# A change to a kernel

A Trainium2 kernel in raw Bass. Each change is traced through the code before it is run; then its result is given, and at the end why.

## The inputs

From the reference program:

~~~python
kernel_name = 'mk_conv_preact_d4_conv_nchw256_r2_007c32'
~~~

The reference program's inputs, by name, type and shape:

~~~text
x: float32 [2, 128, 48, 48]
L0_conv_pw_w: float32 [128, 128]
L0_conv_off_w: float32 [18, 128]
L0_conv_off_b: float32 [18]
L0_conv_dw_w: float32 [128, 3, 3]
L1_conv_w1: float32 [32, 128]
L1_conv_b1: float32 [32]
L1_conv_gamma: float32 [32]
L1_conv_beta: float32 [32]
L1_conv_w2: float32 [6272, 32]
L1_conv_b2: float32 [6272]
L2_conv_w_om: float32 [27, 128, 3, 3]
L2_conv_b_om: float32 [27]
L2_conv_w_dc: float32 [128, 128, 3, 3]
L2_conv_b_dc: float32 [128]
L3_conv_Wq: float32 [128, 128]
L3_conv_Wk: float32 [128, 128]
L3_conv_Wv: float32 [128, 128]
L3_conv_Wo: float32 [128, 128]
~~~

## The kernel

This version passes the check below. Parts that the changes do not touch are left out, as marked.

~~~python
from contextlib import ExitStack
import numpy as np
import concourse.bass as bass
from concourse import mybir
F32 = mybir.dt.float32
BF16 = mybir.dt.bfloat16
I32 = mybir.dt.int32
ALU = mybir.AluOpType
ACT = mybir.ActivationFunctionType
AX = mybir.AxisListType
B, C, H, W = 2, 128, 48, 48
S = H * W
N = B * S
GROUP = 4
ROWS = 8
CH = ROWS * W
NCH = S // CH
BANK = 512
K2 = 9
PW = 50
QT = 20
QN = QT * 128
GUARD = 64
TROWS = QN + GUARD
CORNERS = (0, 1, PW, PW + 1)
TILES = S // 128
SLOTS = 2
K7 = 7
TAPS = K7 * K7
# ... lines 30 to 37 stand in the diff
QC = CH
NQC = S // QC
CHUNKS = NH * NQC
PAIR = 2 * NQC
Q_PARTS = (0, 0, 0, 1, 1, 2)
K_PARTS = (0, 1, 2, 0, 1, 0)
KROWS = len(Q_PARTS) * HD
MROWS = 3
ERING = 4
class Chain:
    def __init__(self, eng, sem):
        self.eng, self.sem, self.count, self.base = eng, sem, 0, 0
    def link(self, ins):
        self.count += 1
        ins.then_inc(self.sem, 1)
        self.eng.wait_ge(self.sem, self.base + self.count)
def semaphores(ctx, nc, prefix, names):
    return {n: ctx.enter_context(nc.semaphore(f"{prefix}_{n}")) for n in names.split()}
GN_SEMS = "stats means var std norm gchain gst "
def norm_vector(nc, dve, s, t, write):
    chain = Chain(dve, s["gchain"])
    for b in range(B):
        for q in range(NCH):
            last = nc.vector.bn_stats(t["bst"][:, b, q, :], t["x"][:, b * S + q * CH:b * S + (q + 1) * CH])
    chain.link(last)
    for b in range(B):
        last = nc.vector.bn_aggr(t["mv"][:, b, :], t["bst"][:, b, :, :].rearrange("p q e -> p (q e)"))
    chain.link(last)
    chain.link(nc.vector.tensor_tensor(t["msq"][:, :], t["mv"][:, :, 0], t["mv"][:, :, 0], ALU.mult))
    nc.vector.tensor_tensor(t["mv"][:, :, 1], t["mv"][:, :, 1], t["msq"][:, :], ALU.add).then_inc(s["stats"], 1)
    dve.wait_ge(s["means"], 1)
    chain.link(nc.vector.tensor_copy(t["gm"][:, :, :].rearrange("p b e -> p (b e)"), t["ps"][:, 0, 0:2 * B]))
    chain.link(nc.vector.tensor_tensor(t["msq"][:, :], t["gm"][:, :, 0], t["gm"][:, :, 0], ALU.mult))
    nc.vector.tensor_tensor(t["var"][:, :], t["gm"][:, :, 1], t["msq"][:, :], ALU.subtract).then_inc(s["var"], 1)
    dve.wait_ge(s["std"], 1)
    chain.link(nc.vector.reciprocal(t["rstd"][:, :], t["std"][:, :]))
    for b in range(B):
        write(b, t["gm"][:, b, 0:1], t["rstd"][:, b:b + 1]).then_inc(s["norm"], 1)
def norm_tensor(nc, pe, s, t):
    pe.wait_ge(s["stats"], 1)
    nc.tensor.matmul(t["ps"][:, 0, 0:2 * B], t["gavg"][:, :], t["mv"][:, :, :].rearrange("p b e -> p (b e)"),
                     start=True, stop=True).then_inc(s["means"], 1)
def norm_scalar(nc, act, s, t):
    act.wait_ge(s["var"], 1)
    nc.scalar.activation(t["std"][:, :], t["var"][:, :], ACT.Sqrt, bias=t["eps"][:, 0:1]).then_inc(s["std"], 1)
def window(img, b, r, ky, kx):
    at = (ROWS * r + ky) * PW + kx
    return img[:, b, at:at + ROWS * PW].rearrange("p (r w) -> p r w", w=PW)[:, :, 0:W]
SAMPLE_SEMS = GN_SEMS + ("zeroed pw_mm image off_mm offs tok_mm tok ot_mm mask chain index table0 table1 "
                         "gap gaps copied gather0 gather1 first_corner summed turned_mm turned out_mm added diag passed")
def sampling_layer(nc, g, modulated):
    R = 27 if modulated else 18
    with ExitStack() as ctx:
        def sb(name, shape, dt=F32):
            return ctx.enter_context(nc.sbuf_tensor(f"l{2 * modulated}_{name}", shape, dt))
        s = semaphores(ctx, nc, f"l{2 * modulated}", SAMPLE_SEMS)
        t = g
        ps = g["ps"]
# ... lines 96 to 122 left out
        with nc.Block() as block:
            @block.gpsimd
            def _(pool):
                nc.gpsimd.memset(gap[:, :], 0.0).then_inc(s["gap"], 1)
                nc.gpsimd.memset(img[:, :, :], 0.0).then_inc(s["zeroed"], 1)
                def tile(b, i, slot):
                    pool.wait_ge(s["summed"], 3 * i + 3)
                    nc.gpsimd.tensor_copy(idx_s[:, slot, :], idx[:, bass.ds(i * K2, K2)])
                    nc.gpsimd.tensor_copy(wts_s[:, slot, :], wts[:, bass.ds(i * K2 * 4, K2 * 4)]) \
                        .then_inc(s["copied"], 1)
                    pool.wait_ge(s["copied"], i + 1)
                    pool.sem_inc(s["passed"], 1)
                    for k in range(K2):
                        nc.gpsimd.indirect_dma_start(
                            corner[:, slot, k, :], None, table[b],
                            bass.IndirectOffsetOnAxis(ap=idx_s[:, slot, k:k + 1], axis=0),
                        ).then_inc(gather[slot], 16)
                for b in range(B):
                    pool.wait_ge(filled[b], 16 * len(CORNERS))
                    pool.wait_ge(s["index"], b + 1)
                    with pool.Fori(b * TILES // 2, (b + 1) * TILES // 2) as turn:
                        for slot in range(SLOTS):
                            tile(b, turn * SLOTS + slot, slot)
            @block.sync
            def _(sp):
                sp.wait_ge(s["gap"], 1)
                for b in range(B):
                    sp.dma_start(table[b][0:GUARD, :], gap[:, :]).then_inc(s["gaps"], 16)
                    sp.dma_start(table[b][QN:TROWS, :], gap[:, :]).then_inc(s["gaps"], 16)
                sp.wait_ge(s["gaps"], 16 * 2 * B)
                for b in range(B):
                    sp.wait_ge(s["tok"], (b + 1) * QT // 4)
                    for j, d in enumerate(CORNERS):
                        lo = GUARD - d
                        sp.dma_start(table[b][lo:lo + QN, j * 128:(j + 1) * 128]
                                     .rearrange("(t p) c -> p t c", p=128),
                                     tok[:, b, :, :]).then_inc(filled[b], 16)
                for b in range(B):
                    sp.wait_ge(filled[b], 16 * len(CORNERS))
            @block.scalar
            def _(act):
                norm_scalar(nc, act, s, t)
                act.wait_ge(s["zeroed"], 1)
                for b in range(B):
                    if not modulated:
                        for r in range(NCH):
                            n = b * NCH + r
                            act.wait_ge(s["pw_mm"], n + 1)
                            nc.scalar.copy(window(img, b, r, 1, 1),
                                           ps[:, n % 2, 0:CH].rearrange("p (r w) -> p r w", w=W)) \
                                .then_inc(s["image"], 1)
                    for r in range(NCH):
                        n = b * NCH + r
                        act.wait_ge(s["off_mm"], n + 1)
                        nc.scalar.activation(offc[:, n * CH:(n + 1) * CH], ps[0:R, 2 + n % 2, 0:CH],
                                             ACT.Identity, bias=offb[:, 0:1]).then_inc(s["offs"], 1)
                    for q in range(QT // 4):
                        n = b * (QT // 4) + q
                        act.wait_ge(s["tok_mm"], n + 1)
                        nc.scalar.copy(tok[:, b, 4 * q:4 * q + 4, :].rearrange("p t c -> p (t c)"),
                                       ps[:, 4 + n % 2, :]).then_inc(s["tok"], 1)
                    if modulated:
                        act.wait_ge(s["ot_mm"], b + 1)
                        nc.scalar.activation(
                            mk[:, b, :].rearrange("p (t k) -> p t k", k=K2),
                            ps[:, 6 + b, 0:TILES * R].rearrange("p (t r) -> p t r", r=R)[:, :, 2 * K2:R],
                            ACT.Sigmoid).then_inc(s["mask"], 1)
                act.sem_inc(s["turned"], SLOTS)
                with act.Fori(0, B * TILES // 2) as turn:
                    for slot in range(SLOTS):
                        i = turn * SLOTS + slot
                        act.wait_ge(gather[slot], turn * (16 * K2) + 16 * K2)
                        act.wait_ge(s["turned_mm"], i + 1)
                        for k in range(K2):
                            last = nc.scalar.activation(samp[:, slot, k, :], corner[:, slot, k, 0:128],
                                                        ACT.Copy, scale=wts_s[:, slot, 4 * k:4 * k + 1])
                        last.then_inc(s["first_corner"], 1)
                    for slot in range(SLOTS):
                        i = turn * SLOTS + slot
                        act.wait_ge(s["turned_mm"], i + 1 + SLOTS)
                        act.wait_ge(s["out_mm"], i + 1)
                        nc.scalar.copy(turned[:, slot, :].rearrange("p (a n) -> p a n", a=3),
                                       ps[:, 3 * slot:3 * slot + 3, 0:CH]).then_inc(s["turned"], 1)
            @block.vector
            def _(dve):
                if modulated:
                    dve.wait_ge(s["zeroed"], 1)
# ... lines 210 to 221 left out
                        last = nc.vector.tensor_scalar(wk[:, k, :], g["ident"][:, :], g["dw"][:, k:k + 1], None,
                                                       ALU.mult)
                    last.then_inc(s["diag"], 1)
                chain = Chain(dve, s["chain"])
# ... lines 226 to 254 left out
                dve.sem_inc(s["summed"], 3 * SLOTS)
                dve.sem_inc(s["added"], SLOTS)
                with dve.Fori(0, B * TILES // 2) as turn:
                    for slot in range(SLOTS):
                        i = turn * SLOTS + slot
                        dve.wait_ge(s["first_corner"], i + 1)
                        for j in range(1, 4):
                            for k in range(K2):
                                last = nc.vector.scalar_tensor_tensor(
# ... lines 264 to 269 left out
                    for slot in range(SLOTS):
                        i = turn * SLOTS + slot
                        dve.wait_ge(s["out_mm"], i + 1 + SLOTS)
                        xt = g["x"][:, bass.ds(i * 128, 128)]
                        if modulated:
                            ins = nc.vector.scalar_tensor_tensor(xt, ps[:, 6 + slot, 0:128], g["b_dc"][:, 0:1], xt,
                                                                 ALU.add, ALU.add)
                        else:
                            ins = nc.vector.tensor_tensor(xt, ps[:, 6 + slot, 0:128], xt, ALU.add)
                        ins.then_inc(s["added"], 1)
            @block.tensor
            def _(pe):
                norm_tensor(nc, pe, s, t)
                for b in range(B):
                    pe.wait_ge(s["norm"], b + 1)
                    if not modulated:
# ... lines 286 to 291 left out
                        pe.wait_ge(s["image"], (b + 1) * NCH)
                    for r in range(NCH):
                        n = b * NCH + r
                        if n >= 2:
                            pe.wait_ge(s["offs"], n - 1)
                        if modulated:
                            for k in range(K2):
                                last = nc.tensor.matmul(ps[0:R, 2 + n % 2, 0:CH], offw[:, k, :],
                                                        window(img, b, r, k // 3, k % 3),
                                                        start=(k == 0), stop=(k == K2 - 1))
                        else:
                            last = nc.tensor.matmul(ps[0:R, 2 + n % 2, 0:CH], offw[:, :],
                                                    window(img, b, r, 1, 1), start=True, stop=True)
                        last.then_inc(s["off_mm"], 1)
                    for q in range(QT // 4):
# ... lines 307 to 309 left out
                        for j in range(4):
                            at = (4 * q + j) * 128
                            last = nc.tensor.transpose(ps[:, 4 + n % 2, j * 128:(j + 1) * 128],
                                                       img[:, b, at:at + 128], g["ident"][:, :])
                        last.then_inc(s["tok_mm"], 1)
                    pe.wait_ge(s["offs"], (b + 1) * NCH)
                    for i in range(TILES):
                        at = b * S + i * 128
                        last = nc.tensor.transpose(ps[:, 6 + b, i * R:(i + 1) * R], offc[:, at:at + 128],
                                                   g["ident"][0:R, 0:R])
# ... lines 320 to 324 left out
                pe.sem_inc(s["turned_mm"], SLOTS)
                pe.sem_inc(s["out_mm"], SLOTS)
                with pe.Fori(0, B * TILES // 2) as turn:
                    for slot in range(SLOTS):
                        i = turn * SLOTS + slot
                        pe.wait_ge(s["summed"], 3 * i + 3 * SLOTS + 3)
                        pe.wait_ge(s["turned"], i + 1)
                        for k in range(K2):
                            last = nc.tensor.transpose(ps[:, 3 * slot + k // 3, (k % 3) * 128:(k % 3 + 1) * 128],
                                                       samp[:, slot, k, :], g["ident"][:, :])
                        last.then_inc(s["turned_mm"], 1)
                        pe.wait_ge(s["turned"], i + 1 + SLOTS)
                        pe.wait_ge(s["added"], i + 1)
                        for k in range(K2):
                            last = nc.tensor.matmul(ps[:, 6 + slot, 0:128], wk[:, k, :],
# ... lines 340 to 354 stand in the diff
        rst = sb("rst", [RP, B * NCH * 6])
        rmv = sb("rmv", [RP, 2])
        rsd = sb("rsd", [RP, 1])
# ... lines 358 to 370 stand in the diff
                act.wait_ge(s["zeroed"], 1)
                for b in range(B):
                    act.wait_ge(s["norm"], b + 1)
                    nc.scalar.copy(pad[:, b, 3 * IW:3 * IW + H * IW].rearrange("p (r w) -> p r w", w=IW)[:, :, 3:3 + W],
                                   xg[:, b * S:(b + 1) * S].rearrange("p (r w) -> p r w", w=W)) \
                        .then_inc(s["padded"], 1)
                for n in range(B * NCH):
                    act.wait_ge(s["red_mm"], n + 1)
                    nc.scalar.activation(red[:, n * CH:(n + 1) * CH], ps[0:RP, n % 2, 0:CH], ACT.Identity,
                                         bias=g["b1"][:, 0:1]).then_inc(s["red"], 1)
# ... lines 381 to 396 stand in the diff
                    last = nc.vector.bn_stats(rst[:, n * 6:(n + 1) * 6], red[:, n * CH:(n + 1) * CH])
                chain.link(last)
                nc.vector.bn_aggr(rmv[:, :], rst[:, :]).then_inc(s["rvar"], 1)
                dve.wait_ge(s["rstd"], 1)
                chain.link(nc.vector.reciprocal(rrs[:, :], rsd[:, :]))
# ... lines 402 to 434 stand in the diff
                for n in range(B * NCH):
                    pe.wait_ge(s["norm"], n // NCH + 1)
                    if n >= 2:
                        pe.wait_ge(s["red"], n - 1)
# ... lines 439 to 470 stand in the diff
def attention_layer(nc, g, out):
    with ExitStack() as ctx:
        def sb(name, shape, dt=F32):
            return ctx.enter_context(nc.sbuf_tensor(f"l3_{name}", shape, dt))
        s = semaphores(ctx, nc, "l3", ATT_SEMS)
        ps = g["ps"]
        xg = sb("xg", [128, N])
        part = sb("part", [128, 2, 3, S], BF16)
        rest = sb("rest", [128, 2, CH])
        v_all = sb("v_all", [128, NH, KT, HD])
        v_s = sb("v_s", [128, 2, KT, 32])
        qs = sb("qs", [KROWS + MROWS, 2, S], BF16)
        ks = sb("ks", [KROWS + MROWS, 2, S], BF16)
        e = sb("e", [128, ERING, QC])
# ... lines 485 to 492 left out
        z_in = sb("z_in", [96, 2, 4, C])
        z_t = sb("z_t", [128, 2, CH])
# ... lines 495 to 498 left out
        with nc.Block() as block:
            @block.sync
            def _(sp):
                for b in range(B):
                    for side in range(2):
                        sp.wait_ge(s["split"], (2 * b + side + 1) * NCH)
                        for p in range(3):
                            r0 = (side * 3 + p) * B * 128 + b * 128
                            sp.dma_start(stack[r0:r0 + 128, :], part[:, side, p, :]).then_inc(s["stored"], 16)
                sp.wait_ge(s["stored"], 16 * 3 * 2 * B)
                def load(n, slot):
                    for side, (tile, parts) in enumerate(((qs, Q_PARTS), (ks, K_PARTS))):
                        for i, p in enumerate(parts):
                            sp.dma_start(tile[HD * i:HD * (i + 1), slot, :],
                                         stack[bass.ds(n * HD + (side * 3 + p) * B * 128, HD), :]) \
                                .then_inc(loaded[slot], 16)
                load(0, 0)
                load(1, 1)
                with sp.Fori(0, NH // 2 - 1) as m:
                    for slot in range(2):
                        sp.wait_ge(s["st_mm"], m * (2 * NQC * KT) + (slot + 1) * NQC * KT)
                        load(m * 2 + (2 + slot), slot)
                for c in range(B * NCH):
                    sp.wait_ge(s["z_added"], c + 1)
                    b, r = divmod(c, NCH)
                    sp.dma_start(out[b, :, r * CH:(r + 1) * CH], g["x"][:, c * CH:(c + 1) * CH]).then_inc(s["saved"], 16)
                sp.wait_ge(s["saved"], 16 * B * NCH)
            @block.gpsimd
            def _(pool):
                chain = Chain(pool, s["pchain"])
# ... lines 529 to 531 left out
                chain.link(nc.gpsimd.tensor_copy(identb[:, :], g["ident"][:, :]))
                nc.gpsimd.memset(v_s[:, :, :, HD:HD + 1], 1.0).then_inc(s["const"], 1)
                pool.wait_ge(s["v_all"], N // 128)
# ... lines 535 to 541 left out
                def split_max(ga, slot):
                    pool.wait_ge(s["negmax"], ga + 1)
                    pool.sem_inc(s["passed"], 1)
# ... lines 545 to 547 left out
                    pool.sem_inc(s["passed"], 1)
                    chain.link(nc.gpsimd.tensor_copy(n2, nr[:, slot, :]))
                    nc.gpsimd.tensor_tensor(n3, nr[:, slot, :], n2, ALU.subtract).then_inc(s["nsplit"], 1)
                split_max(0, 0)
                split_max(1, 1)
                def pair(m, last):
                    for j in range(PAIR):
                        gq = m * PAIR + j
                        if j % NQC == 1 and not (last and j > NQC):
                            n = m * 2 + j // NQC
                            pool.wait_ge(s["av_mm"], n * (NQC * KT) + ERING)
                            pool.sem_inc(s["passed"], 1)
# ... lines 560 to 581 left out
            def _(act):
# ... lines 583 to 600 left out
                act.sem_inc(s["exp"], ERING)
                act.sem_inc(s["o_sb"], 2)
# ... lines 603 to 606 left out
                def rows(gr, head_slot, c):
                    act.wait_ge(s["rows_mm"], gr + 1)
                    nc.scalar.copy(qs[KROWS:KROWS + MROWS, head_slot, c * QC:(c + 1) * QC],
                                   ps[KROWS:KROWS + MROWS, MISC, 0:QC]).then_inc(s["rows"], 1)
# ... lines 611 to 613 left out
                def pair(m, last):
                    for j in range(PAIR):
# ... lines 616 to 624 left out
                        nc.scalar.copy(o_s[:, j % 2, :], ps[:, AV + j % 2, 0:96]).then_inc(s["o_sb"], 1)
# ... lines 626 to 628 left out
                for c in range(B * NCH):
# ... lines 630 to 632 left out
                    nc.scalar.copy(z_t[:, c % 2, :], ps[:, c % 2, 0:CH]).then_inc(s["zt"], 1)
            @block.vector
            def _(dve):
# ... lines 636 to 639 left out
                for b in range(B):
                    for side in range(2):
                        for r in range(NCH):
# ... lines 643 to 645 left out
                            nc.vector.scalar_tensor_tensor(rest[:, n % 2, :], ps[:, n % 2, 0:CH],
                                                           HD ** -0.5 if side == 0 else 1.0, p0,
                                                           ALU.mult, ALU.subtract).then_inc(s["part2"], 1)
                            dve.wait_ge(s["part2"], 2 * n + 1)
                            nc.vector.tensor_copy(p1, rest[:, n % 2, :]).then_inc(s["part2"], 1)
                            dve.wait_ge(s["part2"], 2 * n + 2)
                            nc.vector.tensor_tensor(p2, rest[:, n % 2, :], p1, ALU.subtract).then_inc(s["split"], 1)
                dve.sem_inc(s["max"], 2)
                dve.sem_inc(s["out"], 1)
                def reduce(ga, slot, kt):
                    dve.wait_ge(s["a_mm"], ga * KT + kt + 1)
                    nc.vector.tensor_reduce(mx[:, slot, kt // NQC, kt % NQC:kt % NQC + 1],
                                            ps[:, AB + kt % 2, 0:CH], AX.X, ALU.max).then_inc(s["max"], 1)
# ... lines 659 to 665 left out
                def normalise(at, chunk):
                    dve.wait_ge(s["ot_mm"], at + 1)
                    o4 = ps[0:96, MISC, 0:128].rearrange("p (j d) -> p j d", d=32)
                    nc.vector.reciprocal(rec[:, :], o4[:, :, HD]).then_inc(s["ochain"], 1)
                    dve.wait_ge(s["ochain"], at + 1)
# ... lines 671 to 675 left out
                def pair(m, last):
# ... lines 677 to 689 left out
                for c in range(B * NCH):
                    dve.wait_ge(s["z_mm"], c + 1)
                    xt = g["x"][:, c * CH:(c + 1) * CH]
                    nc.vector.tensor_tensor(xt, ps[:, 2 + c % 2, 0:CH], xt, ALU.add).then_inc(s["z_added"], 1)
            @block.tensor
            def _(pe):
# ... lines 696 to 711 left out
                pe.wait_ge(s["part2"], 2 * 2 * B * NCH)
                pe.wait_ge(s["v_all"], N // 128)
                pe.wait_ge(s["const"], 1)
                pe.sem_inc(s["av_mm"], ERING)
# ... lines 716 to 726 left out
                def rows(gr, slot):
                    pe.wait_ge(s["nsplit"], gr + 1)
                    for i in range(3):
                        last = nc.tensor.matmul(ps[KROWS:KROWS + MROWS, MISC, i * 128:(i + 1) * 128],
                                                nsp[:, slot, i, :], identb[:, :], start=True, stop=True,
                                                tile_position=(0, KROWS))
                    last.then_inc(s["rows_mm"], 1)
# ... lines 734 to 738 left out
                pe.wait_ge(s["rows"], 1)
                for kt in range(2):
                    scores(kt, kt, 0, 0, kt)
                def pair(m, last):
                    for j in range(PAIR):
# ... lines 744 to 748 left out
                        for kt in range(KT):
                            if kt + 2 < KT:
                                scores(gq * KT + (kt + 2), (kt + 2) % 3, (j // NQC) % 2, j % NQC, kt + 2)
                            elif not end:
                                if kt + 2 == KT:
                                    pe.wait_ge(s["rows"], gq + 2)
                                scores(gq * KT + (kt + 2), (kt + 2) % 3, ((j + 1) // NQC) % 2, (j + 1) % NQC,
                                       kt + 2 - KT)
                            if not (last and j >= PAIR - 2):
                                head, c = divmod(j + 2, NQC)
# ... lines 759 to 768 left out
                            if kt == 5 and not end:
                                pe.wait_ge(s["out"], gq + 1)
                                rows(gq + 1, (j + 1) % 2)
                            if kt == 9:
                                if not end:
                                    pe.wait_ge(s["rows"], gq + 2)
                                turn_sums(gq, (j + 1) % 2)
                def turn_sums(at, slot):
                    pe.wait_ge(s["o_sb"], at + 2)
                    pe.wait_ge(s["out"], at + 1)
                    nc.tensor.transpose(ps[0:96, MISC, 0:128], o_s[:, slot, :], g["ident"][:, :]) \
                        .then_inc(s["ot_mm"], 1)
                with pe.Fori(0, NH // 2 - 1) as m:
                    pair(m, False)
                pair(NH // 2 - 1, True)
# ... lines 784 to 786 left out
                pe.wait_ge(s["o_sb"], CHUNKS + 2)
                for c in range(B * NCH):
                    b, r = divmod(c, NCH)
                    if c >= 2:
                        pe.wait_ge(s["zt"], c - 1)
                        pe.wait_ge(s["z_added"], c - 1)
                    pe.wait_ge(s["z_in"], c + 1)
                    for i in range(4):
                        last = nc.tensor.transpose(ps[:, c % 2, 96 * i:96 * (i + 1)], z_in[:, c % 2, i, :],
                                                   g["ident"][0:96, 0:96])
                    last.then_inc(s["zt_mm"], 1)
                    pe.wait_ge(s["zt"], c + 1)
                    nc.tensor.matmul(ps[:, 2 + c % 2, 0:CH], g["wo"][:, :], z_t[:, c % 2, :],
                                     start=True, stop=True).then_inc(s["z_mm"], 1)
# ... lines 801 to 811 stand in the diff
        for name, shape in (("bst", [128, B, NCH, 6]), ("mv", [128, B, 2]), ("msq", [128, B]), ("gm", [128, B, 2]),
                            ("var", [128, B]), ("std", [128, B]), ("rstd", [128, B]), ("eps", [128, 1])):
            g[name] = ctx.enter_context(nc.sbuf_tensor(f"n_{name}", shape, F32))
        g["x"] = ctx.enter_context(nc.sbuf_tensor("x_map", [128, N], F32))
        g["ps"] = ctx.enter_context(nc.psum_tensor("ps", [128, 8, BANK], F32))
        g["loaded"] = ctx.enter_context(nc.semaphore("inputs_loaded"))
        g["load_total"] = 16 * (B + len(CONSTS)) + 1
        with nc.Block() as block:
            @block.sync
            def _(sp):
                for b in range(B):
                    sp.dma_start(g["x"][:, b * S:(b + 1) * S], x[b, :, :]).then_inc(g["loaded"], 16)
                for name, shape in CONSTS:
                    sp.dma_start(g[name][:], consts[name]).then_inc(g["loaded"], 16)
                sp.wait_ge(g["loaded"], g["load_total"])
            @block.gpsimd
            def _(pool):
                nc.gpsimd.memset(g['eps'][:, :], 1e-5).then_inc(g["loaded"], 1)
# ... lines 830 to 836 stand in the diff
            attention_layer(nc, g, out)
def lay_out(i):
    f = np.float32
# ... lines 840 to 849 stand in the diff
        "base": base.reshape(128, -1).astype(f),
        "pw": i["L0_conv_pw_w"].T, "off_w": i["L0_conv_off_w"].T, "off_b": i["L0_conv_off_b"][:, None],
# ... lines 852 to 859 stand in the diff
        "wo": i["L3_conv_Wo"].T,
    }
def kernel(**inputs):
    import concourse.bacc as bacc
    from concourse.bass_utils import run_bass_kernel_spmd
    i = {k: np.asarray(v) for k, v in inputs.items()}
    arrays = {"x": i["x"].reshape(B, C, S)}
    arrays.update(lay_out(i))
    arrays = {k: np.ascontiguousarray(v) for k, v in arrays.items()}
    nc = bacc.Bacc("TRN2", target_bir_lowering=False, num_devices=1)
    aps = {k: nc.dram_tensor(f"in_{k}", v.shape, mybir.dt.from_np(v.dtype), kind="ExternalInput").ap()
           for k, v in arrays.items()}
    out = nc.dram_tensor("out", (B, C, S), F32, kind="ExternalOutput").ap()
    program(nc, aps["x"], aps, out)
    r = run_bass_kernel_spmd(nc, [{f"in_{k}": v for k, v in arrays.items()}], core_ids=[0])
    return r.results[0]["out"].reshape(B, C, H, W)
~~~

## The check

Each version is built for the chip and then run in the instruction-level simulator with its race detector on. The run must end, and the outputs must be finite and agree with the reference within bounds. A version can fail by a data race, a semaphore race, a deadlock, NaN or inf, wrong values, a read of memory that it has not written, or a refusal by the build. The simulator fills memory that was never written with NaN and refuses most reads of bytes that still belong to an earlier tile.

## Change 1, to the kernel above

~~~diff
--- before.py
+++ after.py
@@ -30,8 +30,8 @@
 RED = 32
 IW = W + K7 - 1
 IN = IW * IW
-TG = 3
-NTG = (TAPS + TG - 1) // TG
+RP = 3 * RED
+WQ = 4
 HEADS, HD = 8, 16
 NH = B * HEADS
 KT = S // 128
@@ -340,15 +340,14 @@
                                                     turned[:, slot, k * 128:(k + 1) * 128],
                                                     start=(k == 0), stop=(k == K2 - 1))
                         last.then_inc(s["out_mm"], 1)
-INV_SEMS = GN_SEMS + ("zeroed padded red_mm red rstats rvar rstd rnorm chain relu wgt_mm products acc_used "
-                      "acc_mm added pairs")
+INV_SEMS = GN_SEMS + ("zeroed ones padded red_mm red rstats rvar rstd rnorm chain relu first rest second prepared "
+                      "wgt_mm products dsum psum acc_mm added")
 def involution_layer(nc, g):
     with ExitStack() as ctx:
         def sb(name, shape, dt=F32):
             return ctx.enter_context(nc.sbuf_tensor(f"l1_{name}", shape, dt))
         s = semaphores(ctx, nc, "l1", INV_SEMS)
         ps = g["ps"]
-        RP = TG * RED
         xg = sb("xg", [128, N])
         pad = sb("pad", [128, B, IN])
         red = sb("red", [RP, N])
@@ -358,13 +357,35 @@
         rrs = sb("rrs", [RP, 1])
         scale = sb("scale", [RP, 1])
         shift = sb("shift", [RP, 1])
-        act_c = sb("act_c", [RP, CH])
-        prod = sb("prod", [128, 2, TG, CH])
-        ACC = 6
+        relu = sb("relu", [RP, 2, CH])
+        first = sb("first", [RP, 2, CH], BF16)
+        rest = sb("rest", [RP, 2, CH])
+        mov_a = sb("mov_a", [RP + 1, N], BF16)
+        mov_b = sb("mov_b", [RP + 2, N], BF16)
+        prod = sb("prod", [128, 2, K7, CH])
+        RING = K7
+        ACC = 7
+        PAIRS = B * NCH // 2
+        TP, RW = 2 * TAPS, 2 * K7
         with nc.Block() as block:
             @block.gpsimd
             def _(pool):
                 nc.gpsimd.memset(pad[:, :, :], 0.0).then_inc(s["zeroed"], 1)
+                with pool.Fori(0, PAIRS) as pair:
+                    for row in range(RW):
+                        q = row % 2
+                        def add(i, j):
+                            nc.gpsimd.tensor_tensor(prod[:, q, i, :], prod[:, q, i, :], prod[:, q, j, :],
+                                                    ALU.add).then_inc(s["psum"], 1)
+                        done = pair * TP + (row * K7 + RING)
+                        pool.wait_ge(s["products"], done + 2)
+                        add(0, 1)
+                        pool.wait_ge(s["products"], done + 4)
+                        add(2, 3)
+                        pool.wait_ge(s["psum"], pair * (4 * RW) + (4 * row + 2))
+                        add(0, 2)
+                        pool.wait_ge(s["dsum"], pair * RW + (row + 1))
+                        add(4, 6)
             @block.scalar
             def _(act):
                 norm_scalar(nc, act, s, g)
@@ -381,16 +402,29 @@
                 act.wait_ge(s["rvar"], 1)
                 nc.scalar.activation(rsd[:, :], rmv[:, 1:2], ACT.Sqrt, bias=g["eps"][0:RP, 0:1]).then_inc(s["rstd"], 1)
                 act.wait_ge(s["rnorm"], 1)
-                with act.Fori(0, B * NCH) as c:
-                    act.wait_ge(s["wgt_mm"], NTG * c + 1)
-                    nc.scalar.activation(act_c[:, :], red[:, bass.ds(c * CH, CH)], ACT.Relu,
-                                         bias=shift[:, 0:1], scale=scale[:, 0:1]).then_inc(s["relu"], 1)
+                for n in range(B * NCH + 1):
+                    if n < B * NCH:
+                        src = red[:, n * CH:(n + 1) * CH]
+                        if n >= 2:
+                            act.wait_ge(s["rest"], n - 1)
+                        nc.scalar.activation(relu[:, n % 2, :], src, ACT.Relu, bias=shift[:, 0:1],
+                                             scale=scale[:, 0:1])
+                        nc.scalar.activation(first[:, n % 2, :], src, ACT.Relu, bias=shift[:, 0:1],
+                                             scale=scale[:, 0:1]).then_inc(s["first"], 1)
+                    if n:
+                        m = n - 1
+                        act.wait_ge(s["rest"], m + 1)
+                        nc.scalar.copy(mov_b[RED:2 * RED, m * CH:(m + 1) * CH], rest[RED:2 * RED, m % 2, :])
+                        nc.scalar.copy(mov_a[2 * RED:RP, m * CH:(m + 1) * CH], rest[2 * RED:RP, m % 2, :]) \
+                            .then_inc(s["second"], 1)
             @block.vector
             def _(dve):
                 def write(b, mean, rstd):
                     return nc.vector.tensor_scalar(xg[:, b * S:(b + 1) * S], g["x"][:, b * S:(b + 1) * S],
                                                    mean, rstd, ALU.subtract, ALU.mult)
                 norm_vector(nc, dve, s, g, write)
+                nc.vector.memset(mov_a[RP:RP + 1, :], 1.0)
+                nc.vector.memset(mov_b[RP:RP + 2, :], 1.0).then_inc(s["ones"], 1)
                 chain = Chain(dve, s["chain"])
                 for n in range(B * NCH):
                     dve.wait_ge(s["red"], n + 1)
@@ -402,33 +436,58 @@
                 chain.link(nc.vector.tensor_tensor(scale[:, :], rrs[:, :], g["gamma"][:, :], ALU.mult))
                 chain.link(nc.vector.tensor_tensor(shift[:, :], rmv[:, 0:1], scale[:, :], ALU.mult))
                 nc.vector.tensor_tensor(shift[:, :], g["beta"][:, :], shift[:, :], ALU.subtract).then_inc(s["rnorm"], 1)
+                for n in range(B * NCH + 1):
+                    if n < B * NCH:
+                        at = slice(n * CH, (n + 1) * CH)
+                        dve.wait_ge(s["first"], n + 1)
+                        if n >= 2:
+                            dve.wait_ge(s["prepared"], n - 1)
+                        nc.vector.tensor_copy(mov_a[0:2 * RED, at], first[0:2 * RED, n % 2, :])
+                        nc.vector.tensor_copy(mov_b[0:RED, at], first[0:RED, n % 2, :])
+                        nc.vector.tensor_tensor(rest[:, n % 2, :], relu[:, n % 2, :], first[:, n % 2, :],
+                                                ALU.subtract).then_inc(s["rest"], 1)
+                    if n:
+                        m = n - 1
+                        at = slice(m * CH, (m + 1) * CH)
+                        dve.wait_ge(s["second"], m + 1)
+                        nc.vector.tensor_tensor(mov_b[2 * RED:RP, at], rest[2 * RED:RP, m % 2, :],
+                                                mov_a[2 * RED:RP, at], ALU.subtract).then_inc(s["prepared"], 1)
                 dve.wait_ge(s["padded"], B)
-                dve.sem_inc(s["products"], 2)
+                dve.sem_inc(s["products"], RING)
                 dve.sem_inc(s["added"], 1)
-                with dve.Fori(0, B) as b:
-                    with dve.Fori(0, NCH) as r:
-                        c = b * NCH + r
-                        for q in range(NTG):
-                            taps = range(TG * q, min(TG * q + TG, TAPS))
-                            dve.wait_ge(s["wgt_mm"], NTG * c + q + 2)
-                            dve.wait_ge(s["acc_used"], NTG * c + q + (2 if q == 0 else 1))
-                            for j, k in enumerate(taps):
-                                src = pad[:, :, :].rearrange("p b n -> p (b n)")[
-                                    :, bass.ds(b * IN + r * (ROWS * IW) + (k // K7) * IW, ROWS * IW)] \
-                                    .rearrange("p (r w) -> p r w", w=IW)[:, :, k % K7:k % K7 + W]
-                                last = nc.vector.scalar_tensor_tensor(
-                                    prod[:, q % 2, j, :].rearrange("p (r w) -> p r w", w=W),
-                                    ps[:, TG * (q % 2) + j, 0:CH].rearrange("p (r w) -> p r w", w=W),
-                                    g["b2"][:, k:k + 1], src, ALU.add, ALU.mult)
-                            if len(taps) == TG:
-                                last.then_inc(s["pairs"], 1)
-                                dve.wait_ge(s["pairs"], (NTG - 1) * c + q + 1)
-                                last = nc.vector.tensor_tensor(prod[:, q % 2, 0, :], prod[:, q % 2, 0, :],
-                                                               prod[:, q % 2, 1, :], ALU.add)
-                            last.then_inc(s["products"], 1)
-                        dve.wait_ge(s["acc_mm"], c + 1)
-                        xt = g["x"][:, bass.ds(c * CH, CH)]
-                        nc.vector.tensor_tensor(xt, ps[:, ACC, 0:CH], xt, ALU.add).then_inc(s["added"], 1)
+                flat = pad[:, :, :].rearrange("p b n -> p (b n)")
+                def into_x(c):
+                    xt = g["x"][:, bass.ds(c * CH, CH)]
+                    nc.vector.tensor_tensor(xt, ps[:, ACC, 0:CH], xt, ALU.add).then_inc(s["added"], 1)
+                def rows(pair, b, r2, first):
+                    for row in range(RW):
+                        half, ky = divmod(row, K7)
+                        dve.wait_ge(s["acc_mm"], pair * RW + (row + 1))
+                        for kx in range(K7):
+                            dve.wait_ge(s["wgt_mm"], pair * TP + (row * K7 + kx + 1))
+                            src = flat[:, bass.ds(b * IN + r2 * (2 * ROWS * IW) + (half * ROWS + ky) * IW,
+                                                  ROWS * IW)] \
+                                .rearrange("p (r w) -> p r w", w=IW)[:, :, kx:kx + W]
+                            nc.vector.tensor_tensor(
+                                prod[:, row % 2, kx, :].rearrange("p (r w) -> p r w", w=W),
+                                ps[:, kx, 0:CH].rearrange("p (r w) -> p r w", w=W), src, ALU.mult) \
+                                .then_inc(s["products"], 1)
+                        dve.wait_ge(s["products"], pair * TP + (row * K7 + K7 - 1 + RING))
+                        nc.vector.tensor_tensor(prod[:, row % 2, 4, :], prod[:, row % 2, 4, :],
+                                                prod[:, row % 2, 5, :], ALU.add).then_inc(s["dsum"], 1)
+                        if row == 1 and not first:
+                            dve.wait_ge(s["acc_mm"], pair * RW + 2)
+                            into_x(pair * 2 - 1)
+                        if row == K7 + 1:
+                            dve.wait_ge(s["acc_mm"], pair * RW + (K7 + 2))
+                            into_x(pair * 2)
+                rows(0, 0, 0, True)
+                with dve.Fori(1, NCH // 2) as r2:
+                    rows(r2, 0, r2, False)
+                with dve.Fori(0, NCH // 2) as r2:
+                    rows(r2 + NCH // 2, 1, r2, False)
+                dve.wait_ge(s["acc_mm"], PAIRS * RW + 2)
+                into_x(B * NCH - 1)
             @block.tensor
             def _(pe):
                 norm_tensor(nc, pe, s, g)
@@ -439,32 +498,37 @@
                     nc.tensor.matmul(ps[0:RP, n % 2, 0:CH], g["w1"][:, :], xg[:, n * CH:(n + 1) * CH],
                                      start=True, stop=True).then_inc(s["red_mm"], 1)
                 pe.wait_ge(s["red"], B * NCH)
-                pe.sem_inc(s["wgt_mm"], 1)
-                pe.sem_inc(s["acc_used"], 2)
-                with pe.Fori(0, B * NCH) as c:
-                    pe.wait_ge(s["relu"], c + 1)
-                    def weights(q):
-                        pe.wait_ge(s["products"], NTG * c + q + (2 if q == 0 else 1))
-                        for j, k in enumerate(range(TG * q, min(TG * q + TG, TAPS))):
-                            last = nc.tensor.matmul(ps[:, TG * (q % 2) + j, 0:CH], g["w2"][RED * j:RED * (j + 1), q, :],
-                                                    act_c[RED * j:RED * (j + 1), :], start=True, stop=True)
-                        last.then_inc(s["wgt_mm"], 1)
-                    def add(q):
-                        pe.wait_ge(s["products"], NTG * c + q + 3)
-                        if q == 0:
-                            pe.wait_ge(s["added"], c + 1)
-                        js = (0, 2) if TG * q + TG <= TAPS else (0,)
-                        for j in js:
-                            last = nc.tensor.matmul(ps[:, ACC, 0:CH], g["ident"][:, :], prod[:, q % 2, j, :],
-                                                    start=(q == 0 and j == 0), stop=(q == NTG - 1))
-                        last.then_inc(s["acc_used"], 1)
-                    for q in range(NTG):
-                        weights(q)
-                        if q:
-                            add(q - 1)
-                    add(NTG - 1)
-                    pe.wait_ge(s["acc_used"], NTG * c + NTG + 2)
-                    pe.sem_inc(s["acc_mm"], 1)
+                pe.wait_ge(s["ones"], 1)
+                pe.wait_ge(s["prepared"], B * NCH)
+                pe.sem_inc(s["acc_mm"], 2)
+                def weights(pair, row, kx):
+                    tap, k = row * K7 + kx, row * K7 % TAPS + kx
+                    at = bass.ds(pair * (2 * CH) + (row // K7) * CH, CH)
+                    pe.wait_ge(s["products"], pair * TP + (tap + 1))
+                    nc.tensor.matmul(ps[:, kx, 0:CH], g["wgt_a"][:, k * 128:(k + 1) * 128], mov_a[:, at],
+                                     start=True, stop=False)
+                    nc.tensor.matmul(ps[:, kx, 0:CH], g["wgt_b"][:, k * 128:(k + 1) * 128], mov_b[:, at],
+                                     start=False, stop=True).then_inc(s["wgt_mm"], 1)
+                def add(pair, row):
+                    pe.wait_ge(s["psum"], pair * (4 * RW) + (4 * row + 4))
+                    if row % K7 == 0:
+                        pe.wait_ge(s["added"], pair * 2 + (row // K7 + 1))
+                    for j in (0, 4):
+                        last = nc.tensor.matmul(ps[:, ACC, 0:CH], g["ident"][:, :], prod[:, row % 2, j, :],
+                                                start=(row % K7 == 0 and j == 0),
+                                                stop=(row % K7 == K7 - 1 and j == 4))
+                    last.then_inc(s["acc_mm"], 1)
+                def rows(pair, first):
+                    for row in range(RW):
+                        for kx in range(K7):
+                            weights(pair, row, kx)
+                            if kx == 1 and not (first and row < 2):
+                                add(pair, row - 2)
+                rows(0, True)
+                with pe.Fori(1, PAIRS) as pair:
+                    rows(pair, False)
+                add(PAIRS, -2)
+                add(PAIRS, -1)
 ATT_SEMS = GN_SEMS + ("const proj part1 part2 split v_mm v_all stored loaded0 loaded1 v_slot st_mm exp av_mm "
                       "a_mm max negmax nsplit rows_mm rows o_sb ot_mm ochain out z_in zt_mm zt z_mm z_added saved "
                       "pchain passed")
@@ -801,11 +865,45 @@
 CONSTS = [
     ("ident", [128, 128]), ("gavg", [128, 128]), ("base", [128, TILES * 2 * K2]),
     ("pw", [128, 128]), ("off_w", [128, 18]), ("off_b", [18, 1]), ("dw", [128, K2]),
-    ("w1", [128, TG * RED]), ("b1", [TG * RED, 1]), ("gamma", [TG * RED, 1]), ("beta", [TG * RED, 1]),
-    ("w2", [TG * RED, NTG, 128]), ("b2", [128, TAPS]),
+    ("w1", [128, RP]), ("b1", [RP, 1]), ("gamma", [RP, 1]), ("beta", [RP, 1]),
+    ("w2", [WQ * RED, TAPS * C // WQ]), ("b2", [TAPS, C]),
     ("w_om", [128, K2, 27]), ("b_om", [27, 1]), ("w_dc", [128, K2, 128]), ("b_dc", [128, 1]),
     ("wqk", [128, 2, 128]), ("wv", [128, 128]), ("wo", [128, 128]),
 ]
+def split_involution_weights(nc, g, ctx):
+    M = TAPS * C // WQ
+    g["wgt_a"] = ctx.enter_context(nc.sbuf_tensor("wgt_a", [RP + 1, TAPS * C], BF16))
+    g["wgt_b"] = ctx.enter_context(nc.sbuf_tensor("wgt_b", [RP + 2, TAPS * C], BF16))
+    with ExitStack() as tmp:
+        s = semaphores(tmp, nc, "ws", "chain stacked")
+        wp = [tmp.enter_context(nc.sbuf_tensor(f"wp{i}", [WQ * RED, M], BF16)) for i in range(3)]
+        bp = [tmp.enter_context(nc.sbuf_tensor(f"bp{i}", [TAPS, C], BF16)) for i in range(3)]
+        wr = tmp.enter_context(nc.sbuf_tensor("wr", [WQ * RED, M], F32))
+        br = tmp.enter_context(nc.sbuf_tensor("br", [TAPS, C], F32))
+        with nc.Block() as block:
+            @block.vector
+            def _(dve):
+                chain = Chain(dve, s["chain"])
+                for full, p, rest in ((g["w2"], wp, wr), (g["b2"], bp, br)):
+                    chain.link(nc.vector.tensor_copy(p[0][:, :], full[:, :]))
+                    chain.link(nc.vector.tensor_tensor(rest[:, :], full[:, :], p[0][:, :], ALU.subtract))
+                    chain.link(nc.vector.tensor_copy(p[1][:, :], rest[:, :]))
+                    chain.link(nc.vector.tensor_tensor(p[2][:, :], rest[:, :], p[1][:, :], ALU.subtract))
+            @block.sync
+            def _(sp):
+                sp.wait_ge(s["chain"], 8)
+                total = 0
+                for dst, parts in ((g["wgt_a"], (0, 1, 0)), (g["wgt_b"], (2, 1, 0))):
+                    for j, p in enumerate(parts):
+                        for q in range(WQ):
+                            sp.dma_start(dst[RED * j:RED * (j + 1), q * M:(q + 1) * M],
+                                         wp[p][RED * q:RED * (q + 1), :]).then_inc(s["stacked"], 16)
+                            total += 16
+                for dst, row, p in ((g["wgt_a"], RP, 0), (g["wgt_b"], RP, 1), (g["wgt_b"], RP + 1, 2)):
+                    sp.dma_start(dst[row:row + 1, :].rearrange("o (k c) -> o k c", c=C), bp[p][:, :])\
+                        .then_inc(s["stacked"], 16)
+                    total += 16
+                sp.wait_ge(s["stacked"], total)
 def program(nc, x, consts, out, layers=(0, 1, 2, 3)):
     with ExitStack() as ctx:
         g = {name: ctx.enter_context(nc.sbuf_tensor(f"c_{name}", shape, F32)) for name, shape in CONSTS}
@@ -830,7 +928,9 @@
         if 0 in layers:
             sampling_layer(nc, g, False)
         if 1 in layers:
-            involution_layer(nc, g)
+            with ExitStack() as held:
+                split_involution_weights(nc, g, held)
+                involution_layer(nc, g)
         if 2 in layers:
             sampling_layer(nc, g, True)
         if 3 in layers:
@@ -840,10 +940,9 @@
     pos = np.arange(S).reshape(TILES, 128).T
     tap = np.arange(K2)
     base = np.stack([pos[:, :, None] // W - 1 + tap // 3, pos[:, :, None] % W - 1 + tap % 3], -1)
-    w2 = np.zeros((NTG * TG, RED, C), f)
-    w2[:TAPS] = i["L1_conv_w2"].reshape(C, TAPS, RED).transpose(1, 2, 0)
+    w2 = i["L1_conv_w2"].reshape(C, TAPS, RED).transpose(2, 1, 0).reshape(RED, WQ, TAPS * C // WQ)
     def rep(a):
-        return np.concatenate([a.reshape(RED, -1)] * TG, 0)
+        return np.concatenate([a.reshape(RED, -1)] * 3, 0)
     return {
         "ident": np.eye(128, dtype=f),
         "gavg": np.kron(np.eye(C // GROUP, dtype=f), np.full((GROUP, GROUP), 1.0 / GROUP, f)),
@@ -852,8 +951,7 @@
         "dw": i["L0_conv_dw_w"].reshape(C, K2),
         "w1": rep(i["L1_conv_w1"]).T, "b1": rep(i["L1_conv_b1"]), "gamma": rep(i["L1_conv_gamma"]),
         "beta": rep(i["L1_conv_beta"]),
-        "w2": w2.reshape(NTG, TG, RED, C).transpose(1, 2, 0, 3).reshape(TG * RED, NTG, C),
-        "b2": i["L1_conv_b2"].reshape(C, TAPS),
+        "w2": w2.transpose(1, 0, 2).reshape(WQ * RED, -1), "b2": i["L1_conv_b2"].reshape(C, TAPS).T,
         "w_om": i["L2_conv_w_om"].reshape(27, C, K2).transpose(1, 2, 0), "b_om": i["L2_conv_b_om"][:, None],
         "w_dc": i["L2_conv_w_dc"].reshape(C, C, K2).transpose(1, 2, 0), "b_dc": i["L2_conv_b_dc"][:, None],
         "wqk": np.stack([i["L3_conv_Wq"].T, i["L3_conv_Wk"].T], 1), "wv": i["L3_conv_Wv"].T,
~~~

### Trace

1. The diff, hunk by hunk.
- Constants: TG and NTG go; RP = 96, WQ = 4.
- INV_SEMS: adds ones, first, rest, second, prepared, dsum, psum; drops acc_used, pairs.
- Buffers: relu, first, rest [96,2,384]; mov_a [97,4608] and mov_b [98,4608] bf16; prod [128,2,7,384]; weights in banks 0-6, ACC = bank 7; PAIRS = 6, TP = 98, RW = 14. GpSimd gets a loop of adds on prod.
- ScalarE: relu, first, copies of rest into mov_a and mov_b.
- VectorE: ones rows, bf16 split, product loop, into_x.
- TensorE: two bf16 matmuls per tap, ident adds into bank 7.
- CONSTS: w2 [128,1568], b2 [49,128]; new split_involution_weights builds wgt_a [97,6272], wgt_b [98,6272].
- program and lay_out: the call, new w2 and b2 layouts.

2. SBUF space, bytes per partition, during the layer. x_map 18432, xg 18432, pad 2*2916*4 = 23328, red 18432, relu 3072, first 1536, rest 3072, mov_a and mov_b 18432, prod 21504, wgt_a and wgt_b 25088: 151328. Constants add about 16 KiB (w2 6272, w_dc 4608, base 1296, wqk 1024, w_om 972, several 512). About 165 KiB, well below 208 KiB.

3. split_involution_weights. Eight chain links give chain = 8, matching `sp.wait_ge(s["chain"], 8)`. M = 49*128/4 = 1568. 24 + 3 DMAs, total 432. All are bf16 to bf16, so no cast on the SP queue. The bias DMA writes one partition viewed [1,49,128] from bp [49,128]; partitions come from dim 0 on both sides, 6272 elements each, and later steps stay inside the row. Whether the builder takes these unequal shapes is not visible. Layout: wp rows RED*q.. land in columns q*1568.., restoring column k*128+c. wgt_a rows pair (w0,w1,w0,b0) with mov_a (a0,a0,a1,1); wgt_b (w2,w1,w0,b1,b2) with mov_b (a0,a1,a2,1,1): a consistent three-part product.

4. Operand legality. Memsets start at partition 96; copies start at 0, 32, 64. The two-input `rest[2*RED:RP] - mov_a[2*RED:RP]` starts both at 64. GpSimd's new adds touch only SBUF prod. Matmuls have K = 97 and 98, output 384 columns within one bank. No refusal shows.

5. Split pipeline, ScalarE to VectorE. relu and first slot n%2 are rewritten after `rest >= n-1`, which fires on the rest(n-2) subtraction, behind the copies of first in the VectorE FIFO. rest slot reuse waits `prepared >= n-1`, and prepared(n-2) itself waited second(n-2), so ScalarE's reads are done. ScalarE at n=1 waits rest >= 1, given at VectorE n=0; VectorE n=1 needs first = 2, issued before that wait. prepared ends at 12 = B*NCH. No cycle.

6. TensorE against VectorE. products starts at 7; global tap T makes it 7+T+1. weights(T) waits products >= T+1, meaning product T-7, the previous reader of bank kx, is complete. VectorE waits wgt_mm >= T+1. The dsum add for global row G waits 7G+13, so products through kx=5 are done; slots 4 and 5 are ready. acc_mm starts at 2; add(G) makes it G+3. VectorE row G waits G+1, so add(G-2) has read prod slot G%2. TensorE issues add(G-2) after weights(G,1), which needs only product (G-1,1). Closed without a cycle.

7. Bank 7. add(pair,row-2) with row=0 gives -2: -2%7 = 5, psum wait 4(G+1), correct for G = 14*pair-2. For pair 1, row 1, into_x(1) waits acc_mm >= 16 = add(13) done. add(14) waits added >= 3: seed 1, chunk 0, chunk 1. into_x(0) waits 9 = add(6). Last: 86 = add(83), chunk 11. Counts agree.

8. GpSimd adds, row 0 of pair 0. done = 7.
- `products >= 9`: taps 0,1 done; add(0,1) makes psum 1.
- `products >= 11`: add(2,3) makes psum 2.
- `psum >= 2`: add(0,2) makes psum 3.
- `dsum >= 1`: add(4,6) makes psum 4.

Slot 4 is written by the dsum add, covered. Question: what orders the read of `prod[:, q, 6, :]` after its write, the product for kx=6? GpSimd's last products wait is done+4, kx=3. The only link is dsum.

9. The dsum increment rides on a VectorE instruction whose wait is `pair * TP + (row * K7 + K7 - 1 + RING)` = 13 for row 0. Completion of kx=6 raises products to 14. The wait of 13 is met by kx=5; it does not wait on kx=6. The kx=6 product is only the instruction issued just before the dsum add on the same engine. The Trainium skill, page "VectorE: DVE Perf Modes", states that the drain between consecutive DVE ops is a start-to-start gap and not a data-visibility fence, and that the tail of the previous op's output can still be stale. No semaphore wait carries the kx=6 write to the GpSimd read except through queue order. Against this: step 5 leans on the same pattern, and the VectorE queue is a strict FIFO, with a whole 384-element op between the write and the increment. The printed attention code `pe.wait_ge(s["rows"], ...)` gives no test. In norm_vector, `chain.link(last)` after twelve bn_stats covers all earlier writes by the last one's completion, and sampling increments first_corner only on the last of nine activations. A completion increment on a compute instruction of a FIFO engine therefore covers earlier compute instructions of that engine, kx=6 included; the suspicion closes on `dsum`.

10. GpSimd against itself. add(0,2) reads slots 0 and 2 after `psum >= 4*row+2` (global), both writers complete. add(4,6) touches disjoint slots. TensorE waits psum >= 4G+4 and needs all four adds of row G. Increments come from one engine; value 4G+4 cannot include row G+1, whose adds are issued later. VectorE rewrites slots 1,2,3,6 of row G+2 after add(G), which followed psum 4G+4. Slot 5 was read by VectorE's own dsum add, covered through dsum, psum, acc_mm.

11. Same-engine neighbours on VectorE. The memsets write rows 96-97, disjoint from the copies. into_x writes x while nothing else reads it; its PSUM read of bank 7 never meets TensorE per step 7. `sem_inc(products, RING)` comes before any product increments, and TensorE's first weights write banks 0-1 after `red >= 12`. Bank 0 also held the group means, read before norm. VectorE's final bn_stats read red, not PSUM. The seed `sem_inc(acc_mm, 2)` precedes all adds on the same queue.

12. Accuracy. The three-part bf16 split drops only third-order terms. first is bf16 of the same Relu value, rest is the exact residual. Every mov row and column is written before `prepared >= 12` and `ones >= 1`.

13. Weighing. No certain fault appears; all counts agree at first, middle and last trips. The riskiest new access is GpSimd's read of `prod[:, q, 6, :]` in add(4,6), closed by `pool.wait_ge(s["dsum"], ...)` on an increment that follows the kx=6 product in the VectorE FIFO. Next come the unequal-shape bias DMA and semaphore values near 595 in runtime loops. The forecast is a pass, with a race report as the main alternative.

Verdict before the run: it passes the check (chance of passing: 62 in 100).

### Result

The version passed the check.

## Why change 1 passed

A near version was refused by the build:

~~~text
AssertionError: ran out of SBUF while allocating tensor l0_xg (dt.float32[128, 4608]); need 18432B, have 16064B (base=213280, top=229344)
  line 962, in kernel: program(nc, aps["x"], aps, out)
  line 922, in program: sampling_layer(nc, g, False)
  line 118, in sampling_layer: xg = sb("xg", [128, N])
  line 92, in sb: return ctx.enter_context(nc.sbuf_tensor(f"l{2 * modulated}_{name}", shape, dt))
~~~

From that version to this one (the hunks that bear on the fault; 6 others are left out):

~~~diff
--- before.py
+++ after.py
@@ -918,9 +926,10 @@
             def _(pool):
                 nc.gpsimd.memset(g['eps'][:, :], 1e-5).then_inc(g["loaded"], 1)
-        split_involution_weights(nc, g, ctx)
         if 0 in layers:
             sampling_layer(nc, g, False)
         if 1 in layers:
-            involution_layer(nc, g)
+            with ExitStack() as held:
+                split_involution_weights(nc, g, held)
+                involution_layer(nc, g)
         if 2 in layers:
             sampling_layer(nc, g, True)
~~~

The place where the near version failed was SBUF space in the first sampling layer, not in the involution layer. `wgt_a` and `wgt_b` are bf16 with 49*128 = 6272 columns: 12544 bytes each, 25088 bytes per partition together. They are entered into the ExitStack passed to `split_involution_weights`, so, by the code, they stay allocated until that stack closes.

The near version called `split_involution_weights(nc, g, ctx)` ahead of `sampling_layer(nc, g, False)`, so both tensors were live through layer 0. The message shows the cost: `l0_xg` needs 18432 B and has 16064 B, which is 2368 B short.

This version wraps the call in `with ExitStack() as held:` around `involution_layer(nc, g)`. The weights are allocated after layer 0 has released its buffers and are freed before `sampling_layer(nc, g, True)`. At `l0_xg` that leaves about 16064 + 25088 = 41152 B, if the six hunks left out change no size held at that point. Layer 0's other buffers are left out, so its total cannot be formed.

The permanent constants also shrink against the earlier passing kernel: `w2` goes from 8704 to 6272 B and `b2` from 196 to 512 B, a net 2116 B less. Layers 0, 2 and 3 therefore have at least the room they had. Layer 1 holds 151328 B plus 17760 B of constants and a few small tensors.

The trace in hindsight. The forecast was right. Steps 6 to 10 decided it, and their semaphore counts recount correctly. Step 2 summed layer 1 only and never tied `held` to the space of the other layers; the near version was refused in layer 0.

Step 2's "Constants add about 16 KiB" is low: CONSTS come to 17760 bytes, 17.3 KiB. Its 151328 holds.

Step 9 closed the slot 6 read partly on patterns in the passing code. The result settles for the check that `dsum` covers it, and that the builder accepts the bias DMA from [49,128] into [1,49,128], which step 3 left open. Neither was run on the chip.

To carry over. When a change adds SBUF tensors outside a layer's own scope, find which ExitStack holds them and add their bytes to every layer that runs while that stack is open, not only to the layer that uses them.
